# A change to a kernel

A Trainium2 kernel in raw Bass. Each change is traced through the code before it is run; then its result is given, and at the end why.

## The inputs

From the reference program:

~~~python
kernel_name = 'mk_hybrid_d1_jaxref_r8_3d8558'
~~~

The reference program's inputs, by name, type and shape:

~~~text
L0_attn_a_x: float32 [2, 2048, 128]
L0_attn_a_wq: float32 [1, 128, 128]
L0_attn_a_wk: float32 [1, 128, 128]
L0_attn_a_wv: float32 [1, 128, 128]
L0_attn_a_wo: float32 [1, 128, 128]
L0_attn_b_Wq: float32 [128, 1024]
L0_attn_b_Wk: float32 [128, 1024]
L0_attn_b_Wv: float32 [128, 1024]
L0_attn_b_Wf: float32 [128, 1024]
L0_attn_b_Wb: float32 [128, 16]
L0_attn_b_A_log: float32 [16]
L0_attn_b_dt_bias: float32 [1024]
L0_attn_b_Wg: float32 [128, 1024]
L0_attn_b_bg: float32 [1024]
L0_attn_b_Wo: float32 [1024, 128]
L0_attn_b_norm_w: float32 [64]
L0_ffn_W_r: float32 [128, 128]
L0_ffn_W_k: float32 [128, 128]
L0_ffn_W_v: float32 [128, 128]
L0_ffn_mu_r: float32 [128]
L0_ffn_mu_k: float32 [128]
~~~

## The kernel

This version passes the check below. Parts that the changes do not touch are left out, as marked.

~~~python
from contextlib import ExitStack
import numpy as np
import concourse.bass as bass
from concourse import mybir
F32 = mybir.dt.float32
F32R = mybir.dt.float32r
ALU = mybir.AluOpType
ACT = mybir.ActivationFunctionType
AX = mybir.AxisListType
P = 128
B, T, C = 2, 2048, 128
NT = T // P
GT = 4
G = GT * P
NG = T // G
H, D = 16, 64
HD = H * D
NP = H // 2
# ... lines 19 to 88 left out
def qkv_phase(nc, io, X, const, qk_hi, qk_lo, V):
    ctx = ExitStack()
    with ctx:
        sb = lambda name, shape, dt=F32: ctx.enter_context(nc.sbuf_tensor("qkv_" + name, shape, dt))
        sem = lambda name: ctx.enter_context(nc.semaphore("qkv_" + name))
        psum = lambda name: ctx.enter_context(nc.psum_tensor("qkv_" + name, [P, G], F32))
# ... lines 95 to 123 left out
        GROUPS = B * NG
# ... lines 125 to 128 left out
        def exists(g):
            return not isinstance(g.m, int) or 0 <= g.m < GROUPS
# ... lines 131 to 134 left out
        block = ctx.enter_context(nc.Block())
# ... lines 136 to 307 left out
def attention_phase(nc, io, X, const, qk_hi, qk_lo, V, w5_hi, w5_lo, ffn_weights, tables, next_norm):
    ctx = ExitStack()
    with ctx:
        sb = lambda name, shape, dt=F32: ctx.enter_context(nc.sbuf_tensor("at_" + name, shape, dt))
        sem = lambda name: ctx.enter_context(nc.semaphore("at_" + name))
# ... lines 313 to 315 left out
        PARTS = 10
        WIDTH = 5 * HD // (B * PARTS)
# ... lines 318 to 325 left out
        total = sb("total", [P, 2, 2])
        o_n = sb("o_n", [P, 2, P])
        oT = sb("oT", [P, 2, P])
        s_ps = ctx.enter_context(nc.psum_tensor("at_s_ps", [P, T], F32))
        t_ps = [ctx.enter_context(nc.psum_tensor(f"at_t_ps{k}", [P, G], F32)) for k in range(2)]
        o_ps = [ctx.enter_context(nc.psum_tensor(f"at_o_ps{k}", [P, G], F32)) for k in range(2)]
# ... lines 332 to 343 left out
        block = ctx.enter_context(nc.Block())
# ... lines 345 to 369 left out
        JOB = {job: k for k, job in enumerate(jobs)}
        def ring(b, job):
            k = JOB[job]
# ... lines 373 to 375 left out
        def copy_probs(eng, copy, b, n, j):
            k, before = ring(b, ("probs", n, j))
# ... lines 378 to 400 left out
        def _(eng):
# ... lines 402 to 411 left out
            def split_w5(b, k):
                eng.wait_ge(w5_loaded[k % 2], 16 * (b * (PARTS // 2) + k // 2 + 1))
                part = bass.ds((b * PARTS + k) * WIDTH, WIDTH)
                eng.tensor_copy(w5_hi[:, part], w5_raw[:, k % 2, :]).then_inc(w5_hi_done, 1)
                eng.wait_ge(w5_hi_done, b * PARTS + k + 1)
                eng.tensor_tensor(w5_lo[:, part], w5_raw[:, k % 2, :], w5_hi[:, part].bitcast(F32),
# ... lines 418 to 427 left out
        def _(eng):
# ... lines 429 to 445 left out
            def wait_bank(b, job):
                k, before = ring(b, job)
# ... lines 448 to 456 left out
            def values(b, n, j):
                N = b * NT + n
                k, before = ring(b, ("probs", n, j))
# ... lines 460 to 465 left out
                for t in range(min(GT, n + 1 - j * GT)):
# ... lines 467 to 471 left out
                    elif t == GT - 1:
# ... lines 473 to 477 left out
            def project_o(b, n):
                k, before = ring(b, ("oT", n, 0))
# ... lines 480 to 504 left out
        def _(eng):
# ... lines 506 to 521 left out
            def sum_rows(b, n):
                N = b * NT + n
                eng.wait_ge(exp_ready, b * BLK[NT] + BLK[n + 1] + CREDIT)
                eng.tensor_reduce(total[:, n % 2, 0:1], psums[:, n % 2, 0:blocks(n)], AX.X, ALU.add).then_inc(total_step, 1)
                eng.wait_ge(total_step, 2 * N + 1)
                eng.reciprocal(total[:, n % 2, 1:2], total[:, n % 2, 0:1]).then_inc(total_step, 1)
            def copy_oT(b, n):
                k, before = ring(b, ("oT", n, 0))
                eng.wait_ge(t_full[k], before + 1)
                eng.tensor_copy(oT[:, n % 2, :], t_ps[k][:, 0:P]).then_inc(t_read[k], 1)
            def residual(b, n):
                k, before = ring(b, ("wo", n, 0))
# ... lines 534 to 539 left out
            for b in range(B):
                maxima(b, 0)
                maxima(b, 1)
                for n in range(NT + 2):
# ... lines 544 to 556 left out
                    if b == B - 1 and n == NT - 2:
                        k, before = ring(b, ("wo", GT - 1, 0))
# ... lines 559 to 561 left out
        def _(eng):
            def exponentials(b, n):
                N = b * NT + n
                eng.wait_ge(ntop_step, 2 * N + 2)
                if n >= 2:
                    k, before = ring(b, ("probs", n - 2, blocks(n - 2) - 1))
# ... lines 568 to 574 left out
            def scale_o(b, n):
# ... lines 576 to 578 left out
                eng.activation(o_n[:, n % 2, :], o_ps[n % 2][:, 0:P], ACT.Copy, scale=total[:, n % 2, 1:2]).then_inc(o_ready, 1)
# ... lines 580 to 624 left out
def ffn_phase(nc, X, const, weights, norm, name, out=None, tables=None, next_norm=None):
    normed = 2
    wr, wk_hi, wk_lo, wv = weights.wr, weights.wk_hi, weights.wk_lo, weights.wv
    ctx = ExitStack()
    with ctx:
        sb = lambda what, shape, dt=F32: ctx.enter_context(nc.sbuf_tensor(name + what, shape, dt))
        sem = lambda what: ctx.enter_context(nc.semaphore(name + what))
        psum = lambda what: ctx.enter_context(nc.psum_tensor(name + what, [P, G], F32))
# ... lines 633 to 649 left out
        GROUPS = B * NG
# ... lines 651 to 654 left out
        def exists(g):
            return not isinstance(g.m, int) or 0 <= g.m < GROUPS
# ... lines 657 to 662 left out
        block = ctx.enter_context(nc.Block())
# ... lines 664 to 716 left out
        def _(eng):
# ... lines 718 to 734 left out
            def square(g):
# ... lines 736 to 739 left out
                eng.activation(k_act[:, g.b, :], k_pos[:, g.b, :], ACT.Square).then_inc(k_act_ready, 1)
            def slot(g):
# ... lines 742 to 746 left out
                if tables is not None and isinstance(g.m, int):
                    if g.m < 2:
                        tables.scalar_heads(eng, range(g.m * H // 2, (g.m + 1) * H // 2))
                    elif GROUPS - 2 <= g.m < GROUPS:
                        half = g.m - (GROUPS - 2)
                        tables.scalar_pairs(eng, range(half * NP // 2, (half + 1) * NP // 2))
                    elif g.m == GROUPS:
# ... lines 754 to 798 left out
PROJ = [("k", 0), ("k", 1), ("v", 0), ("v", 1), ("q", 0), ("q", 1), ("f", 0), ("f", 1), ("g", 0), ("g", 1)]
W = B * P
# ... lines 801 to 803 left out
def place_of(h):
    return (h % 2) * (NP // 2) + h // 4, slice((h // 2) % 2 * D, ((h // 2) % 2 + 1) * D)
def chunk(c):
    return slice(c * L, (c + 1) * L)
def w5_part(dst, w5, k):
    kind, half = PROJ[k // 2]
    if kind not in "fg":
        return dst, w5[:, k * HALF:(k + 1) * HALF]
    base, odd, part = PROJ.index((kind, 0)) * G, half, k % 2
    src = w5[:, base + part * G:base + (part + 1) * G].rearrange("c (j o d) -> c j o d", j=4, o=2)
    return dst.rearrange("c (j d) -> c j d", j=4), src[:, :, odd, :]
class Ring:
    def __init__(self, jobs, has, steps, banks):
        self.banks = banks
        self.place = {}
        had = [0] * banks
        for m in steps:
            for job in jobs:
                if has(m, job):
                    bank = len(self.place) % banks
                    self.place[m, job] = bank, had[bank]
                    had[bank] += 1
    def turn(self, m, job):
        return self.place[m, job]
class LinearTables:
    def __init__(self, io, const, sb, sem):
        self.io, self.const = io, const
        self.rate = sb("lt_rate", [P, H])
        self.rate_col = sb("lt_rate_col", [P, NP])
# ... lines 833 to 838 left out
    def make_room(self, nc, sb):
        with ExitStack() as whole:
            self.w_out = whole.enter_context(nc.sbuf_tensor("lt_w_out", [P, NP, P], F32))
        self.w_out_lo = sb("lt_w_out_lo", [P, NP, P], F32R)
        self.w_out_hi = sb("lt_w_out_hi", [P, NP, P], F32R)
        self.w_beta = sb("lt_w_beta", [P, H])
        self.norm_w = sb("lt_norm_w", [P, 1])
        self.bias_f = sb("lt_bias_f", [P, NP])
        self.bias_g = sb("lt_bias_g", [P, NP])
        self.decay = sb("lt_decay", [P, H, L])
        self.decay_q = sb("lt_decay_q", [P, NP, L])
        self.decay_k = sb("lt_decay_k", [P, H])
        self.decay_s = sb("lt_decay_s", [P, NP])
# ... lines 852 to 855 left out
        self.spread = sb("lt_spread", [P, NP, P], F32R)
        self.parts = sb("lt_parts", [P, B, P], F32R)
        self.state = sb("lt_state", [P, B, NP, D])
    def sync_rates(self, eng):
        src = self.io["a_log"].rearrange("(o n) -> o n", o=1).broadcast_to([P, H])
        eng.dma_start(self.rate[:, :], src).then_inc(self.rates_loaded, 16)
        for half in range(2):
            src = self.io["a_log_pairs"][half:half + 1, :].broadcast_to([D, NP])
            eng.dma_start(self.rate_col[half * D:(half + 1) * D, :], src).then_inc(self.rates_loaded, 16)
    LOADS = 15
    def sync(self, eng):
        io, loaded = self.io, self.loaded
        for half in range(2):
            rows = slice(half * D, (half + 1) * D)
            for odd in range(2):
                chunks = slice(odd * NP // 2, (odd + 1) * NP // 2)
                for row, where in (("dt_bias", self.bias_f), ("bg", self.bias_g)):
                    src = io[row].rearrange("(i h o d) -> d h o i", h=2, o=2, d=D)
                    eng.dma_start(where[rows, chunks], src[:, half, odd, :], allow_slow_non_contiguous=True).then_inc(loaded, 16)
                src = io["w_out"].rearrange("(i h o d) m -> d h o i m", h=2, o=2, d=D)
                eng.dma_start(self.w_out[rows, chunks, :], src[:, half, odd, :, :]).then_inc(loaded, 16)
# ... lines 877 to 879 left out
    def scalar_rates(self, eng):
# ... lines 881 to 883 left out
        for c in range(2):
            for where, at in ((self.lag, C_LAG), (self.strict, C_STRICT)):
                eng.activation(where[chunk(c), :], self.const[chunk(c), at + c * L:at + (c + 1) * L], ACT.Copy).then_inc(self.rate_step, 1)
# ... lines 887 to 898 left out
    def scalar_rest(self, eng):
        for c, left in enumerate((C_LAG + L, C_LEFT)):
            eng.activation(self.decay_k[chunk(c), :], self.rate[chunk(c), :], ACT.Exp,
                           scale=self.const[chunk(c), left:left + 1]).then_inc(self.decay_exp, 1)
# ... lines 903 to 915 left out
    def gpsimd_selectors(self, eng):
        eng.wait_ge(self.cleared, 7)
        for r in range(2):
            for low in range(2):
                rows = slice(low * D, (low + 1) * D)
# ... lines 921 to 934 left out
class LastFfn:
# ... lines 936 to 948 left out
    GROUPS = B * NG
# ... lines 950 to 1028 left out
    def square(self, eng, g):
# ... lines 1030 to 1034 left out
        eng.activation(self.k_act[:, g % 2, :], self.k_pos[:, g % 2, :], ACT.Square).then_inc(self.k_act_ready, 1)
    def clear(self, eng):
        eng.memset(self.xT[:, :, 0:1], 0.0).then_inc(self.set_up, 1)
    def low_part(self, eng, g):
        eng.wait_ge(self.hi_ready, g + 1)
        eng.tensor_tensor(self.x_lo[:, g % 2, :], self.xT[:, g % 2, :], self.x_hi[:, g % 2, :].bitcast(F32), ALU.subtract).then_inc(self.lo_ready, 1)
    def roots(self, eng, g):
        self.norm.inverse_roots(eng, Tile(0, g))
def linear_phase(nc, X, const, w5_hi, w5_lo, tables, norm, next_norm, weights, out):
    ctx = ExitStack()
    with ctx:
        sb = lambda what, shape, dt=F32: ctx.enter_context(nc.sbuf_tensor("la_" + what, shape, dt))
        sem = lambda what: ctx.enter_context(nc.semaphore("la_" + what))
        psum = lambda what: ctx.enter_context(nc.psum_tensor("la_" + what, [P, G], F32))
        w_beta, bias_f, bias_g = tables.w_beta, tables.bias_f, tables.bias_g
        decay, decay_q, decay_k, decay_s = tables.decay, tables.decay_q, tables.decay_k, tables.decay_s
        mhalf, ones, zeros, pick, spread = tables.mhalf, tables.ones, tables.zeros, tables.pick, tables.spread
        parts, state = tables.parts, tables.state
        ident = const[:, C_IDENT:C_IDENT + P]
        xn = norm.xn
        xT = sb("xT", [P, W])
        x_hi = sb("x_hi", [P, 2, W], F32R)
        x_lo = sb("x_lo", [P, 2, W], F32R)
        qT = sb("qT", [P, NP, W])
        f = sb("f", [P, NP, W])
        kT = sb("kT", [P, B, NP, P])
        qdT = sb("qdT", [P, B, NP, P])
# ... lines 1062 to 1067 stand in the diff
        u_hi = sb("u_hi", [P, NP, W], F32R)
        u_lo = sb("u_lo", [P, NP, W], F32R)
        sq_k = next_norm.xn[:, :, :].rearrange("p b g -> p (b g)")
        ssk = sb("ssk", [P, B * H])
# ... lines 1072 to 1081 stand in the diff
        s_ps = [psum(f"s_ps{c}") for c in range(2)]
        full, read = bank_sems(sem, "full", BANKS), bank_sems(sem, "read", BANKS)
        names = ("xt_ready xlo_ready beta_ready qsq_ready ksq_ready usq_ready ksq_summed ssk_ready coef_step vb_ready kd_ready "
                 "qd_first qd_second faded_first faded_second o_full u_ready ug_ready scale_step attended recalled w_hi_ready w_lo_ready "
                 "uhi_ready ulo_ready").split()
        s = {n: sem(n) for n in names}
        up_full, up_read = bank_sems(sem, "up_full", 2), bank_sems(sem, "up_read", 2)
        k, v = [None, None], [None, None]
        with ExitStack() as keys_and_values:
            for odd in range(2):
                for where, what in ((k, "k"), (v, "v")):
                    where[odd] = keys_and_values.enter_context(nc.sbuf_tensor(f"la_{what}{odd}", [P, B, HD], F32))
        ffn = LastFfn(nc, X, const, weights, next_norm, out,
                      lambda what, shape, dt=F32: ctx.enter_context(nc.sbuf_tensor("f2_" + what, shape, dt)),
                      lambda what: ctx.enter_context(nc.semaphore("f2_" + what)),
                      {"xt": s_ps[1], "k": s_ps[0], "r": o_ps[0], "o": o_ps[1]})
        def exists(m):
            return 0 <= m < NT
        def has(m, job):
            if job == "xt":
                return exists(m + 2)
            if job in ("su", "sT", "sB", "y", "yt") or job[0] == "b" and job != "be":
                return exists(m - 1)
            if job in ("be", "s00", "s01") or job[0] in "kqv":
                return exists(m + 1)
# ... lines 1107 to 1113 stand in the diff
        def free(eng, m, job):
            bank, before = ring.turn(m, job)
            if before:
                eng.wait_ge(read[bank], before)
            return bank
        def written(eng, m, job):
            bank, before = ring.turn(m, job)
            eng.wait_ge(full[bank], before + 1)
            return bank
        def taken(eng, m, job):
            bank, before = ring.turn(m, job)
            eng.wait_ge(read[bank], before + 1)
        def tile(b):
            return slice(b * P, (b + 1) * P)
        def part(b, c):
            return slice(b * P + c * L, b * P + (c + 1) * L)
        def by_head(ap):
            return ap.rearrange("p (h d) -> p h d", d=D)
        def over_d(ap):
            return ap.unsqueeze(2).broadcast_to([P, H, D])
        def two(bank):
            return ps[bank][:, :].rearrange("p (r t) -> p r t", r=2)
        def four(where):
            return where[:, :].rearrange("p (r t) -> p r t", r=4)
        def decay_queries(eng, m, b):
            taken(eng, m - 1, "q3")
            if m > 0:
                eng.wait_ge(s["o_full"], B * (m - 1) + b + 1)
            by_chunk = lambda ap: ap.rearrange("p r (c t) -> p r c t", c=2)
            eng.tensor_tensor(by_chunk(qdT[:, b, :, :]), by_chunk(qT[:, :, tile(b)]),
                              decay_q[:, :, :].unsqueeze(2).broadcast_to([P, NP, 2, L]), ALU.mult).then_inc(s["qd_second" if b else "qd_first"], 1)
        block = ctx.enter_context(nc.Block())
        @block.tensor
        def _(eng):
# ... lines 1148 to 1153 left out
            def betas(n):
                bank = free(eng, n - 1, "be")
# ... lines 1156 to 1164 left out
            def by_token(m, job):
                n, b, half = m + 1, int(job[1]) // 2, int(job[1]) % 2
                if job == "k0":
                    eng.wait_ge(s["xlo_ready"], n + 1)
                bank = free(eng, m, job)
                at = (AT_K if job[0] == "k" else AT_V) + half * G
                three(ps[bank][:, :], (x_hi[:, n % 2, tile(b)], x_lo[:, n % 2, tile(b)]),
                      (w5_hi[:, at:at + G], w5_lo[:, at:at + G])).then_inc(full[bank], 1)
            def by_feature(m, job):
                n = m + 1 if job[0] == "q" else m
                bank = free(eng, m, job)
                for r in range(2):
                    at = {"q": AT_Q, "f": AT_F, "g": AT_G}[job[0]] + (2 * int(job[1]) + r) * P
                    mm = three(ps[bank][:, r * W:(r + 1) * W], (w5_hi[:, at:at + P], w5_lo[:, at:at + P]),
                               (x_hi[:, n % 2, :], x_lo[:, n % 2, :]))
                mm.then_inc(full[bank], 1)
            def turn_k(m, b):
                for half in range(2):
                    taken(eng, m, f"k{2 * b + half}")
                banks = [free(eng, m, f"kT{2 * b + c}") for c in range(2)]
                for r in range(NP):
                    for c, bank in enumerate(banks):
                        mm = eng.transpose(ps[bank][:, r * L:(r + 1) * L], k[(m + 1) % 2][chunk(c), b, r * P:(r + 1) * P], ident[chunk(c), chunk(c)])
                        if r == NP - 1:
                            mm.then_inc(full[bank], 1)
            def scores(m, b):
                for job in ("kT2", "kT3") if b else ("kT0", "kT1", "q3"):
                    taken(eng, m - 1, job)
                at = scored(m, b)
                banks = [free(eng, at, f"s{b}{odd}") for odd in range(2)]
                for r in range(NP):
                    for c in range(2):
                        for odd, bank in enumerate(banks):
                            rows = slice(odd * D, (odd + 1) * D)
                            mm = eng.matmul(ps[bank][chunk(c), r * L:(r + 1) * L], kT[rows, b, r, chunk(c)], qT[rows, r, part(b, c)],
                                            start=True, stop=True)
                            if r == NP - 1 and c == 1:
                                mm.then_inc(full[bank], 1)
            def attend(m, b, turn):
                if turn == 0:
# ... lines 1205 to 1207 left out
                    for odd in range(2):
                        taken(eng, scored(m, b), f"s{b}{odd}")
                else:
                    eng.wait_ge(s["attended"], 2 * (B * m + b) + 1)
                for i in range(4):
                    for h in (4 * i, 4 * i + 1, 4 * i + 2, 4 * i + 3):
                        rows, own = place_of(h)[1], (turn + h) % 2
                        mm = eng.matmul(o_ps[h % 2][rows, part(i, own)], v[m % 2][chunk(own), b, h * D:(h + 1) * D], pT[chunk(own), h, :],
                                        start=(i == 0 and turn == 0), stop=False, skip_group_check=True)
                mm.then_inc(s["attended"], 1)
            def recall(m, b, c):
                if c == 0:
                    eng.wait_ge(s["attended"], 2 * (B * m + b + 1))
                    eng.wait_ge(s["qd_second" if b else "qd_first"], m + 1)
                    if m > 0:
                        eng.wait_ge(up_read[1], B * (m - 1) + b + 1)
                else:
                    eng.wait_ge(up_read[0], B * m + b + 1)
                for i in range(4):
                    for h in (4 * i, 4 * i + 3, 4 * i + 2, 4 * i + 1):
                        rows, own = place_of(h)[1], slice(h % 2 * D, (h % 2 + 1) * D)
                        mm = eng.matmul(o_ps[h % 2][rows, part(i, c)], state[own, b, h // 2, :], qdT[own, b, h // 2, chunk(c)],
                                        start=False, stop=True, skip_group_check=True)
                mm.then_inc(s["o_full" if c else "recalled"], 1)
            def update(*which):
                for m, b, c in which:
                    eng.wait_ge(s["kd_ready"], B * m + b + 1)
                    eng.wait_ge(s["vb_ready"], B * m + b + 1)
                    if m > 0 or b > 0:
                        eng.wait_ge(up_read[c], B * m + b)
                for h in range(H):
                    rows, cols = slice((h % 2) * D, (h % 2 + 1) * D), slice(h * D, (h + 1) * D)
                    for m, b, c in which:
                        mm = eng.matmul(s_ps[c][rows, (h // 2) * D:(h // 2 + 1) * D], k[m % 2][chunk(c), b, cols], v[m % 2][chunk(c), b, cols],
                                        start=True, stop=True)
                        if h == H - 1:
                            mm.then_inc(up_full[c], 1)
            def sum_squares(m, job):
                bank = free(eng, m, job)
# ... lines 1247 to 1260 stand in the diff
                bank = free(eng, m, "sT")
                for b in range(B):
                    mm = eng.transpose(ps[bank][:, tile(b)], total[:, tile(b)], ident)
                mm.then_inc(full[bank], 1)
            def turn_scales(m):
                eng.wait_ge(s["scale_step"], 3 * m)
                bank = free(eng, m, "sB")
                for b in range(B):
                    mm = eng.transpose(ps[bank][:, tile(b)], parts[:, b, :].bitcast(F32), ident)
                mm.then_inc(full[bank], 1)
            def spread_scales(m, j):
                if j == 0:
                    taken(eng, m, "sB")
                bank = free(eng, m, f"b{j}")
                for r in range(2):
                    mm = eng.matmul(ps[bank][:, r * W:(r + 1) * W], spread[:, 2 * j + r, :], scT[:, :], start=True, stop=True)
                mm.then_inc(full[bank], 1)
            def project_out(m):
                if m == 1:
                    eng.wait_ge(s["w_lo_ready"], 1)
                eng.wait_ge(s["ulo_ready"], 4 * m)
                bank = free(eng, m, "y")
                out = ps[bank][:, 0:W]
                for c in range(NP):
                    eng.matmul(out, tables.w_out_hi[:, c, :], u_hi[:, c, :], start=(c == 0), stop=False)
                    eng.matmul(out, tables.w_out_hi[:, c, :], u_lo[:, c, :], start=False, stop=False)
                    mm = eng.matmul(out, tables.w_out_lo[:, c, :], u_hi[:, c, :], start=False, stop=(c == NP - 1))
                mm.then_inc(full[bank], 1)
            def turn_y(m):
                taken(eng, m, "y")
                bank = free(eng, m, "yt")
                for b in range(B):
                    mm = eng.transpose(ps[bank][:, tile(b)], yT[:, tile(b)], ident)
                mm.then_inc(full[bank], 1)
            def step(m):
                prv, now, nxt = exists(m - 1), exists(m), exists(m + 1)
                if now:
                    by_feature(m, "f0")
                    by_feature(m, "f1")
# ... lines 1300 to 1305 stand in the diff
                if now:
                    by_feature(m, "f3")
                if nxt:
                    betas(m + 1)
                    by_token(m, "k0")
                    by_token(m, "k1")
                    by_token(m, "v0")
                    by_token(m, "v1")
                if now:
                    attend(m, 0, 0)
                if nxt:
                    turn_k(m, 0)
                if now:
                    attend(m, 0, 1)
                    scores(m, 1)
                    recall(m, 0, 0)
                if nxt:
                    by_token(m, "k2")
                    by_token(m, "k3")
# ... lines 1325 to 1331 stand in the diff
                elif now:
# ... lines 1333 to 1345 stand in the diff
                if prv:
                    project_out(m)
                if now:
                    by_feature(m, "g0")
                    by_feature(m, "g1")
                if prv:
                    turn_y(m)
                if now:
                    by_feature(m, "g2")
                    attend(m, 1, 0)
                if nxt:
                    turn_k(m, 1)
                if now:
                    attend(m, 1, 1)
                if nxt:
                    scores(m + 1, 0)
                if now:
                    recall(m, 1, 0)
                    by_feature(m, "g3")
                if exists(m + 2):
                    turn_x(m + 2)
                if m == LAST:
                    ffn.turn(eng, 1)
                if now:
                    recall(m, 1, 1)
                if now and nxt:
                    update((m, 1, 1), (m + 1, 0, 0))
# ... lines 1373 to 1376 left out
            sum_squares(NT, "su")
# ... lines 1378 to 1387 left out
                spread_scales(NT, j)
            ffn.keys(eng, 2)
            ffn.receptance(eng, 2)
            project_out(NT)
            ffn.values(eng, 1)
            ffn.values(eng, 2)
            turn_y(NT)
            ffn.receptance(eng, 3)
            ffn.keys(eng, 3)
            ffn.turn(eng, 4)
            ffn.values(eng, 3)
            for g in range(4, ffn.GROUPS):
                if g + 1 < ffn.GROUPS:
                    ffn.turn(eng, g + 1)
                ffn.receptance(eng, g)
                if g > 4:
                    ffn.values(eng, g - 1)
                ffn.keys(eng, g)
            ffn.values(eng, ffn.GROUPS - 1)
        @block.vector
        def _(eng):
            def decayed(m, b):
                if m > 0 or b > 0:
                    eng.wait_ge(s["attended"], 2 * (B * m + b))
                for odd in range(2):
                    bank = written(eng, scored(m, b), f"s{b}{odd}")
# ... lines 1414 to 1419 stand in the diff
                taken(eng, m - 1, "sq")
                bank = written(eng, m, "su")
                eng.tensor_tensor(total[:, :], ps[bank][:, 0:W], ssq[:, :], ALU.add).then_inc(read[bank], 1)
            def gather_totals(m):
                bank = written(eng, m, "sT")
                rows = ps[bank][:, 0:W].rearrange("p (q r) -> p q r", r=32)
                eng.tensor_copy(scale[:, :, :].rearrange("p b (j r) -> p (b j) r", r=4), rows[:, :, 0:4]).then_inc(read[bank], 1)
            def scale_u(m, j):
                eng.wait_ge(s["ug_ready"], B * m)
                bank = written(eng, m, f"b{j}")
                part = u[:, 2 * j:2 * j + 2, :]
                eng.tensor_tensor(part, two(bank), part, ALU.mult).then_inc(read[bank], 1)
            def low_u(m, j):
                eng.wait_ge(s["uhi_ready"], 4 * (m - 1) + j + 1)
                part = slice(2 * j, 2 * j + 2)
                eng.tensor_tensor(u_lo[:, part, :], u[:, part, :], u_hi[:, part, :].bitcast(F32), ALU.subtract).then_inc(s["ulo_ready"], 1)
            def sum_k(n, b):
                eng.wait_ge(s["ksq_ready"], B * n + b + 1)
                if b == 0 and n > 0:
                    eng.wait_ge(s["coef_step"], 3 * n)
                eng.tensor_reduce(ssk[:, b * H:(b + 1) * H], by_head(sq_k), AX.X, ALU.add).then_inc(s["ksq_summed"], 1)
            def guard_k(n):
                eng.wait_ge(s["ksq_summed"], B * (n + 1))
                eng.tensor_scalar(ssk[:, :], ssk[:, :], L2_EPS ** 2, 4.0, ALU.max, ALU.mult).then_inc(s["ssk_ready"], 1)
            def gate_o(m, b):
                eng.wait_ge(s["o_full"], B * m + b + 1)
                taken(eng, m, "f3")
                if b == 0 and m > 0:
                    eng.wait_ge(s["ulo_ready"], 4 * m)
                for odd in range(2):
                    part = slice(odd * NP // 2, (odd + 1) * NP // 2)
                    eng.scalar_tensor_tensor(u[:, part, tile(b)], f[:, part, tile(b)], 1.0, four(o_ps[odd]),
                                             ALU.add, ALU.mult).then_inc(s["u_ready"], 1)
            def gate_u(m, b):
                taken(eng, m, "g3")
# ... lines 1455 to 1457 left out
            def new_state(m, b, c):
                eng.wait_ge(up_full[c], B * m + b + 1)
                if c == 0:
                    eng.wait_ge(s["recalled"], B * m + b + 1)
                eng.wait_ge(s["faded_second" if c else "faded_first"], B * m + b + 1)
                eng.tensor_tensor(state[:, b, :, :], s_ps[c][:, :].rearrange("p (r e) -> p r e", r=NP), faded[:, b, :, :],
                                  ALU.add).then_inc(up_read[c], 1)
            def residual(m):
                bank = written(eng, m, "yt")
                xs = X[:, :, :].rearrange("p (b t) c -> p b t c", b=B)[:, :, m - 1:m, :]
                ys = ps[bank][:, 0:W].rearrange("p (b t c) -> p b t c", b=B, t=1)
                eng.tensor_tensor(xs, ys, xs, ALU.add).then_inc(read[bank], 1)
            def normalize(n):
                written(eng, n - 4, "xt")
                norm.normalize(eng, Tile(0, n))
            def split_w_out():
                eng.wait_ge(s["w_hi_ready"], 1)
                eng.tensor_tensor(tables.w_out_lo[:, :, :], tables.w_out[:, :, :], tables.w_out_hi[:, :, :].bitcast(F32),
                                  ALU.subtract).then_inc(s["w_lo_ready"], 1)
            def split_w_out():
                eng.wait_ge(s["w_hi_ready"], 1)
                eng.tensor_tensor(tables.w_out_lo[:, :, :], tables.w_out[:, :, :], tables.w_out_hi[:, :, :].bitcast(F32),
                                  ALU.subtract).then_inc(s["w_lo_ready"], 1)
            def step(m):
                prv, now, nxt = exists(m - 1), exists(m), exists(m + 1)
                if prv and now:
# ... lines 1484 to 1489 stand in the diff
                if now:
                    decay_queries(eng, m, 1)
                if now and exists(m + 2):
                    normalize(m + 2)
                if m == LAST:
                    ffn.moments(eng, 2)
                    ffn.moments(eng, 3)
# ... lines 1497 to 1503 stand in the diff
                    new_state(m, 0, 1)
                if prv:
                    for j in range(4):
                        scale_u(m, j)
                    for j in range(4):
                        low_u(m, j)
                if nxt:
                    sum_k(m + 1, 1)
                    guard_k(m + 1)
                if m == LAST - 1:
                    ffn.normalize(eng, 0)
                    ffn.normalize(eng, 1)
                if now:
                    gate_o(m, 0)
                if m >= -1 and exists(m + 3):
                    norm.moments(eng, Tile(0, m + 3))
                if m == LAST - 2:
                    ffn.moments(eng, 0)
                    ffn.moments(eng, 1)
                if prv:
                    residual(m)
                if m == LAST:
                    ffn.normalize(eng, 2)
                if now:
                    new_state(m, 1, 0)
                if nxt:
                    decayed(m + 1, 0)
                if now:
# ... lines 1532 to 1545 left out
                low_u(NT, j)
            ffn.moments(eng, 4)
            ffn.output(eng, 1)
            ffn.normalize(eng, 4)
            ffn.moments(eng, 5)
            residual(NT)
            ffn.normalize(eng, 5)
            taken(eng, NT, "yt")
            ffn.moments(eng, 6)
            ffn.output(eng, 2)
            ffn.output(eng, 3)
            ffn.normalize(eng, 6)
            ffn.moments(eng, 7)
            ffn.output(eng, 4)
            ffn.normalize(eng, 7)
            for g in range(5, ffn.GROUPS):
                ffn.output(eng, g)
        @block.scalar
        def _(eng):
            def silu_token(m, job):
                n, b, half = m + 1, int(job[1]) // 2, int(job[1]) % 2
                if exists(m - 1):
                    eng.wait_ge(up_full[1], B * (m - 1) + b + 1)
                bank = written(eng, m, job)
                where = k if job[0] == "k" else v
                eng.activation(where[n % 2][:, b, half * G:(half + 1) * G], ps[bank][:, :], ACT.Silu).then_inc(read[bank], 1)
            def silu_q(m, j):
# ... lines 1573 to 1579 stand in the diff
                where, bias = (f, bias_f) if kind == "f" else (gate, bias_g)
                if j == 0 and m > 0:
                    if kind == "f":
                        eng.wait_ge(s["u_ready"], 2 * B * m)
                    else:
                        eng.wait_ge(s["ug_ready"], B * m)
                        written(eng, m, "y")
                bank = written(eng, m, f"{kind}{j}")
                for r in range(2):
                    c = 2 * j + r
                    act = eng.activation(where[:, c, :], ps[bank][:, r * W:(r + 1) * W], ACT.Tanh, bias=bias[:, c:c + 1], scale=0.5)
# ... lines 1591 to 1598 stand in the diff
                eng.wait_ge(tables.w_ready, 1)
                eng.activation(tables.w_out_hi[:, :, :], tables.w_out[:, :, :], ACT.Copy).then_inc(s["w_hi_ready"], 1)
            def copy_kT(m, j):
                b, c = j // 2, j % 2
                bank = written(eng, m, f"kT{j}")
                eng.activation(kT[:, b, :, chunk(c)], ps[bank][:, :].rearrange("p (r t) -> p r t", r=NP), ACT.Copy).then_inc(read[bank], 1)
            def copy_scales(m):
                bank = written(eng, m, "sB")
                eng.activation(scT[:, :], ps[bank][:, 0:W], ACT.Copy).then_inc(read[bank], 1)
            def copy_y(m):
                bank = written(eng, m, "y")
                eng.activation(yT[:, :], ps[bank][:, 0:W], ACT.Copy).then_inc(read[bank], 1)
            def copy_x(n):
                if n > 0:
                    eng.wait_ge(s["xlo_ready"], n)
                    written(eng, n - 2, "be")
                bank = written(eng, n - 2, "xt")
                eng.activation(xT[:, :], ps[bank][:, 0:W], ACT.Copy).then_inc(s["xt_ready"], 1)
                eng.activation(x_hi[:, n % 2, :], ps[bank][:, 0:W], ACT.Copy).then_inc(read[bank], 1)
            def beta_tanh(n):
                if n > 0:
                    eng.wait_ge(s["coef_step"], 3 * n)
                bank = written(eng, n - 1, "be")
                eng.activation(beta[:, :], ps[bank][:, 0:B * H], ACT.Tanh, scale=0.5).then_inc(read[bank], 1)
            def square_k(n, b):
                taken(eng, n - 1, f"k{2 * b + 1}")
# ... lines 1625 to 1641 stand in the diff
                if prv:
                    square_u(m - 1, 1)
                if now:
                    for j in range(4):
                        gates(m, "f", j)
                if nxt:
# ... lines 1648 to 1662 stand in the diff
                    square_k(m + 1, 0)
# ... lines 1664 to 1682 stand in the diff
                    ffn.copy_x(eng, 0)
                if prv:
                    copy_y(m)
                if now:
                    square_u(m, 0)
                    for j in range(3):
                        gates(m, "g", j)
                if nxt:
                    copy_kT(m, 2)
                    copy_kT(m, 3)
                if now:
                    gates(m, "g", 3)
                if exists(m + 2):
                    copy_x(m + 2)
                if m == LAST:
                    ffn.copy_x(eng, 1)
            for m in STEPS[:-1]:
                step(m)
            square_u(LAST, 1)
            ffn.square(eng, 0)
            ffn.copy_x(eng, 2)
            ffn.tanh(eng, 0)
            ffn.square(eng, 1)
            ffn.tanh(eng, 1)
            ffn.copy_x(eng, 3)
            copy_scales(NT)
            for j in range(4):
# ... lines 1710 to 1722 left out
        def _(eng):
            def low_x(n):
                eng.wait_ge(s["xt_ready"], n + 1)
                taken(eng, n - 2, "xt")
                if n > 1:
                    written(eng, n - 2, "g3")
                eng.tensor_tensor(x_lo[:, n % 2, :], xT[:, :], x_hi[:, n % 2, :].bitcast(F32), ALU.subtract).then_inc(s["xlo_ready"], 1)
            def coefficients(n):
                taken(eng, n - 1, "be")
# ... lines 1732 to 1738 left out
            def weigh_v(n, b):
                eng.wait_ge(s["coef_step"], 3 * (n + 1))
                taken(eng, n - 1, f"v{2 * b}")
                taken(eng, n - 1, f"v{2 * b + 1}")
                own = by_head(v[n % 2][:, b, :])
                eng.tensor_tensor(own, own, over_d(coef[:, b * H:(b + 1) * H]), ALU.mult).then_inc(s["vb_ready"], 1)
            def decay_keys(n, b):
                eng.wait_ge(s["ksq_ready"], B * n + b + 1)
                for half in range(2):
                    written(eng, n - 1, f"kT{2 * b + half}")
                own = by_head(k[n % 2][:, b, :])
                eng.tensor_tensor(own, own, over_d(decay_k[:, :]), ALU.mult).then_inc(s["kd_ready"], 1)
            def fade(m, b, c):
                if c > 0:
                    eng.wait_ge(up_read[0], B * m + b + 1)
                elif m > 0:
                    eng.wait_ge(up_read[1], B * (m - 1) + b + 1)
                over_e = decay_s[:, :].unsqueeze(2).broadcast_to([P, NP, D])
                eng.tensor_tensor(faded[:, b, :, :], state[:, b, :, :], over_e, ALU.mult).then_inc(s["faded_second" if c else "faded_first"], 1)
            def invert_totals(m):
                taken(eng, m, "sT")
# ... lines 1760 to 1766 left out
            def step(m):
                prv, now, nxt = exists(m - 1), exists(m), exists(m + 1)
                if now:
                    decay_queries(eng, m, 0)
                if now and exists(m + 2):
# ... lines 1772 to 1774 left out
                if prv:
                    invert_totals(m)
                if now and nxt:
                    decay_keys(m, 1)
                if now and nxt:
                    fade(m, 0, 1)
                if now:
# ... lines 1782 to 1785 left out
                if nxt:
# ... lines 1787 to 1791 left out
                if now and nxt:
# ... lines 1793 to 1820 left out
def build(nc, io, out):
    ctx = ExitStack()
    with ctx:
        sb = lambda name, shape, dt=F32: ctx.enter_context(nc.sbuf_tensor(name, shape, dt))
# ... lines 1825 to 1828 left out
        sem = lambda name: ctx.enter_context(nc.semaphore(name))
# ... lines 1830 to 1832 left out
        with ExitStack() as attention:
            qk_hi = attention.enter_context(nc.sbuf_tensor("qk_hi", [P, 2 * B * T], F32R))
            qk_lo = attention.enter_context(nc.sbuf_tensor("qk_lo", [P, 2 * B * T], F32R))
            V = attention.enter_context(nc.sbuf_tensor("V", [P, B * NT, C], F32))
# ... lines 1837 to 1843 left out
def constants():
# ... lines 1845 to 1853 left out
    half = C // 2
    freqs = np.power(np.float32(ROTARY_BASE), -np.arange(half, dtype=np.float32) / np.float32(half)).astype(np.float32)
# ... lines 1856 to 1858 left out
def kernel(**inputs):
# ... lines 1860 to 1867 left out
    arrays = {
# ... lines 1869 to 1876 left out
        "w5": np.concatenate([big[kind][:, half * G:(half + 1) * G] for kind, half in PROJ], axis=1),
# ... lines 1878 to 1881 left out
        "a_log_pairs": a["L0_attn_b_A_log"].reshape(NP, 2).T,
# ... lines 1883 to 1892 left out
~~~

## The check

Each version is built for the chip and then run in the instruction-level simulator with its race detector on. The run must end, and the outputs must be finite and agree with the reference within bounds. A version can fail by a data race, a semaphore race, a deadlock, NaN or inf, wrong values, a read of memory that it has not written, or a refusal by the build. The simulator fills memory that was never written with NaN and refuses most reads of bytes that still belong to an earlier tile. The race detector takes semaphore waits and drains, with what follows from them, as order. Queue order serves between TensorE's matmuls and transposes, except in the row-tile case below; on another engine it does not order a compute instruction's write after an earlier compute instruction's read, whatever the distance. It also counts as data races, when nothing orders them, two engines on one PSUM bank and 32-partition quadrant, reads included; two matmuls from different row tiles of one tiling mode into one bank and quadrant; and two Pool instructions in which different Q7 cores both read or both write the same 16 partitions, the cores being counted from each operand's start partition. A wait on an engine's compute instruction covers its earlier compute instructions. Most reads of SBUF or PSUM bytes last written under another tensor's name are refused, padding included.

## Change 1, to the kernel above

~~~diff
--- before.py
+++ after.py
@@ -1062,6 +1062,7 @@
         pT = sb("pT", [P, H, L])
         faded = sb("faded", [P, B, NP, D])
         u = sb("u", [P, NP, W])
+        sq_q = sb("sq_q", [P, NP, W])
         with ExitStack() as before_scaling:
             sq = before_scaling.enter_context(nc.sbuf_tensor("la_sq", [P, NP, W], F32))
             gate = before_scaling.enter_context(nc.sbuf_tensor("la_gate", [P, NP, W], F32))
@@ -1072,10 +1073,12 @@
         beta = sb("beta", [P, B * H])
         coef = sb("coef", [P, B * H])
         ssq = sb("ssq", [P, W])
-        total = sb("total", [P, W])
+        with ExitStack() as before_scales:
+            total = before_scales.enter_context(nc.sbuf_tensor("la_total", [P, W], F32))
+        with ExitStack() as before_output:
+            scT = before_output.enter_context(nc.sbuf_tensor("la_scT", [P, W], F32R))
+        yT = sb("yT", [P, W])
         scale = sb("scale", [P, B, H])
-        scT = sb("scT", [P, W], F32R)
-        yT = sb("yT", [P, W])
         BANKS = 4
         ps = [psum(f"ps{r}") for r in range(BANKS)]
         o_ps = [psum(f"o_ps{r}") for r in range(2)]
@@ -1107,7 +1110,7 @@
             return exists(m)
         STEPS = range(-2, NT + 1)
         LAST = NT - 1
-        ring = Ring(("f0 f1 su f2 sT f3 be k0 k1 v0 v1 kT0 kT1 s10 s11 k2 k3 sq sB b0 b1 b2 b3 v2 v3 q0 q1 q2 q3 y g0 g1 yt g2 "
+        ring = Ring(("f0 f1 su sq f2 sT f3 be k0 k1 v0 v1 kT0 kT1 s10 s11 k2 k3 sB v2 b0 b1 b2 b3 v3 q0 q1 q2 q3 y g0 g1 yt g2 "
                      "kT2 kT3 s00 s01 g3 xt").split(), has, STEPS, BANKS)
         def scored(m, b):
             return m - 1 if b == 0 else m
@@ -1247,14 +1250,14 @@
                 if job == "sq":
                     if m == 0:
                         eng.wait_ge(tables.ones_set, 10)
-                    eng.wait_ge(s["qsq_ready"], 2 * (m + 1))
+                    eng.wait_ge(s["qsq_ready"], m + 1)
                 else:
                     eng.wait_ge(s["usq_ready"], B * m)
                 for r in range(2):
                     for quad in range(4):
                         chunk = 2 * quad + r if job == "sq" else 4 * r + quad
                         mm = eng.matmul(ps[bank][32 * quad:32 * (quad + 1), 0:W], pick[:, r if job == "sq" else 2 + r, :],
-                                        sq[:, chunk, :], start=(r == 0), stop=(r == 1))
+                                        (sq_q if job == "sq" else sq)[:, chunk, :], start=(r == 0), stop=(r == 1))
                 mm.then_inc(full[bank], 1)
             def turn_totals(m):
                 taken(eng, m, "su")
@@ -1300,6 +1303,7 @@
                 if prv:
                     sum_squares(m, "su")
                 if now:
+                    sum_squares(m, "sq")
                     by_feature(m, "f2")
                 if prv:
                     turn_totals(m)
@@ -1325,7 +1329,6 @@
                 if m == 0:
                     update((m, 0, 0))
                 if now:
-                    sum_squares(m, "sq")
                     recall(m, 0, 1)
                 if now and nxt:
                     update((m, 0, 1), (m, 1, 0))
@@ -1333,13 +1336,15 @@
                     update((m, 1, 0))
                 if prv:
                     turn_scales(m)
+                if nxt:
+                    by_token(m, "v2")
+                if prv:
                     for j in range(4):
                         spread_scales(m, j)
                 if m == LAST:
                     eng.wait_ge(up_read[1], B * LAST)
                     ffn.turn(eng, 0)
                 if nxt:
-                    by_token(m, "v2")
                     by_token(m, "v3")
                     for j in range(4):
                         by_feature(m, f"q{j}")
@@ -1414,6 +1419,8 @@
                     eng.tensor_tensor(pT[:, odd::2, :], ps[bank][:, :].rearrange("p (r t) -> p r t", r=NP), decay[:, odd::2, :],
                                       ALU.mult).then_inc(read[bank], 1)
             def guard_q(m):
+                if m > 0:
+                    taken(eng, m, "su")
                 bank = written(eng, m, "sq")
                 eng.tensor_scalar(ssq[:, :], ps[bank][:, 0:W], L2_EPS ** 2, 256 * RMS_EPS, ALU.max, ALU.mult).then_inc(read[bank], 1)
             def add_totals(m):
@@ -1484,6 +1491,9 @@
                     new_state(m - 1, 1, 1)
                 if prv:
                     add_totals(m)
+                if now:
+                    guard_q(m)
+                if prv:
                     gather_totals(m)
                     gate_u(m - 1, 0)
                     gate_u(m - 1, 1)
@@ -1497,7 +1507,6 @@
                 if now:
                     decayed(m, 1)
                     new_state(m, 0, 0)
-                    guard_q(m)
                 if nxt:
                     sum_k(m + 1, 0)
                 if now and nxt:
@@ -1573,7 +1582,7 @@
                 if j == 0 and exists(m):
                     eng.wait_ge(s["qd_first"], m + 1)
                     eng.wait_ge(s["qd_second"], m + 1)
-                    eng.wait_ge(s["qsq_ready"], 2 * (m + 1))
+                    eng.wait_ge(s["qsq_ready"], m + 1)
                 bank = written(eng, m, f"q{j}")
                 eng.activation(qT[:, 2 * j:2 * j + 2, :], two(bank), ACT.Silu).then_inc(read[bank], 1)
             def gates(m, kind, j):
@@ -1591,8 +1600,6 @@
                 act.then_inc(read[bank], 1)
             def high_u(m, j):
                 taken(eng, m, f"b{j}")
-                if j == 0 and exists(m):
-                    written(eng, m, "sq")
                 part = slice(2 * j, 2 * j + 2)
                 eng.activation(u_hi[:, part, :], u[:, part, :], ACT.Copy).then_inc(s["uhi_ready"], 1)
             def high_w_out():
@@ -1625,17 +1632,15 @@
                 if n > 0 or b > 0:
                     eng.wait_ge(s["ksq_summed"], B * n + b)
                 eng.activation(sq_k, k[n % 2][:, b, :], ACT.Square).then_inc(s["ksq_ready"], 1)
-            def square_q(m, half):
-                if half == 0 and m > 0:
-                    written(eng, m, "su")
-                part = slice(half * NP // 2, (half + 1) * NP // 2)
-                eng.activation(sq[:, part, :], qT[:, part, :], ACT.Square).then_inc(s["qsq_ready"], 1)
+            def square_q(n):
+                taken(eng, n - 1, "q3")
+                if n > 0:
+                    written(eng, n - 1, "sq")
+                eng.activation(sq_q[:, :, :], qT[:, :, :], ACT.Square).then_inc(s["qsq_ready"], 1)
             def square_u(m, b):
                 eng.wait_ge(s["u_ready"], 2 * (B * m + b + 1))
                 if b == 0 and m > 0:
                     written(eng, m, "y")
-                elif b == 0:
-                    written(eng, m, "sq")
                 eng.activation(sq[:, :, tile(b)], u[:, :, tile(b)], ACT.Square).then_inc(s["usq_ready"], 1)
             def step(m):
                 prv, now, nxt = exists(m - 1), exists(m), exists(m + 1)
@@ -1648,15 +1653,11 @@
                     beta_tanh(m + 1)
                     silu_token(m, "k0")
                     silu_token(m, "k1")
-                if now:
-                    square_q(m, 0)
                 if nxt:
                     silu_token(m, "v0")
                     silu_token(m, "v1")
                     copy_kT(m, 0)
                     copy_kT(m, 1)
-                if now:
-                    square_q(m, 1)
                 if nxt:
                     silu_token(m, "k2")
                     silu_token(m, "k3")
@@ -1664,19 +1665,18 @@
                 if prv:
                     copy_scales(m)
                 if nxt:
+                    silu_token(m, "v2")
                     square_k(m + 1, 1)
                 if prv:
                     high_u(m, 0)
                     high_u(m, 1)
-                if nxt:
-                    silu_token(m, "v2")
-                if prv:
                     high_u(m, 2)
                     high_u(m, 3)
                 if nxt:
                     silu_token(m, "v3")
                     for j in range(4):
                         silu_q(m, j)
+                    square_q(m + 1)
                 if m == -1:
                     high_w_out()
                 if m == LAST:
~~~

### Trace

1. Hunks in order.
- Allocation: new SBUF `sq_q` [P, NP, W] F32, 8 x 256 x 4 = 8192 bytes per partition.
- `total`, `scT`, `yT`, 1024 bytes each: `total` and `scT` each sit in an ExitStack that closes at once, so the three share one 1 KiB place. `scale` now follows.
- Ring: `sq` moves to after `su`, and `v2` to before `b0`. Four banks.
- Tensor: `sum_squares` waits `qsq_ready` at `m + 1` and reads `sq_q` for job `sq`. Its call moves between `su` and `f2`. `by_token(m, "v2")` moves before `spread_scales`.
- Vector: `guard_q` gains `taken(eng, m, "su")` and moves between `add_totals` and `gather_totals`.
- Scalar: `silu_q` waits `m + 1`. `high_u` loses `written "sq"`. `square_q(n)` is one instruction after the `silu_q` calls. `square_u` loses its b == 0, m == 0 wait. `silu_token "v2"` moves before `square_k(m + 1, 1)`.

2. Space. Growth is 8192 - 2048 = 6144 bytes per partition. X, const, the norm buffers and the LastFfn buffers are left out, so no total can be formed. This stays a residual risk, not a finding.

3. Does tensor issue order still equal ring order? In a full step the calls give f0 f1 su sq f2 sT f3 be k0 k1 v0 v1 kT0 kT1 s10 s11 k2 k3 sB v2 b0 b1 b2 b3 v3 q0..q3 y g0 g1 yt g2 kT2 kT3 s00 s01 g3 xt. That is the new string, 40 jobs. At m = 0, without `prv`, it is f0 f1 sq f2 f3 be ..., k3 v2 v3, and `has` drops the same jobs. At LAST it is f0 f1 su sq f2 sT f3 s10 s11 sB b0..b3 y g0 g1 yt g2 g3, again matching. Each bank alternates write and read strictly by `free`, so `full` and `read` counts cannot be met by another job's increment.

4. Can the moved jobs close a cycle? Full step, indices from 0: sq(3) needs the read of the previous step's xt, made by scalar `copy_x` in that step. f3(6) needs su read by `add_totals`. be(7) needs sq read by `guard_q`, which comes right after `add_totals` and before `gather_totals`, and waits only for su's read and sq's write. sT(5) needs `taken su` and f1's read, neither of which depends on be. k1(9) needs sT read by `gather_totals`. No cycle there.

5. Later jobs: v2(19) needs s11(15) read by `decayed(m, 1)`. On vector that stands before `scale_u`, and the waits printed ahead of it concern earlier jobs. b0 needs sB taken: scalar does k2, k3, `square_k(m+1, 0)`, `copy_scales`. b2(22) needs sB's read. b3(23) needs v2 read: `silu_token v2` is now directly after `copy_scales`, ahead of every `high_u`. Had it stayed between `high_u` 1 and 2 it would also have drained. `square_k(m+1, 1)` waits `ksq_summed` B*n + 1 from `sum_k(m+1, 0)`, which vector issues before `scale_u`. `high_u(m, 3)` needs b3 read by `scale_u`, which does not need v3 or q. v3(24) needs b0's read. It closes.

6. First trip, m = 0: the last jobs of step -1 are kT3 s00 s01 xt. f0 waits kT3, f1 waits s00, and sq waits s01, read by `decayed(0, 0)` in vector's step -1. k0 (index 6) waits sq's read by `guard_q(0)`, the first vector work printed for step 0. At LAST, s10 (index 7) waits sq's read, b3 waits sB's. Both close. The `ones_set` wait of 10 is now met sooner; its increments are left out, and nothing printed makes them depend on tensor's step 0.

7. `sq_q`: who writes before the read? In step -1 `square_q(0)` follows `silu_q(-1, 0..3)`, and `taken(eng, n - 1, "q3")` waits for the q3 activation, which covers the three before it. `qsq_ready` becomes 1, and sq(0) waits for 1. Middle, m = 5: `square_q(5)` in step 4 makes 6, and sq(5) waits 6. Last, m = 15: 16 increments, wait 16. Step 15 has no `nxt`, so none follows. The write covers all 2048 columns, under its own name.

8. Is `sq_q` overwritten while read? `square_q(n)` waits `written(n - 1, "sq")`, the completed matmuls of tile n - 1. Is `qT` overwritten while squared? `silu_q(m, 0)` waits `qsq_ready` at m + 1, that is `square_q(m)`. At m = -1 the guard `exists(m)` skips it, and no square exists. Closed.

9. `ssq`: `add_totals(m)` must read the value of `guard_q(m - 1)`, and `guard_q(m)` now comes after it. `taken(m - 1, "sq")` orders the read after the write. `taken(m, "su")` is the increment of `add_totals(m)` itself, so the overwrite waits for the read. `guard_q(0)` needs none. `add_totals(1)` pairs u of tile 0 with q of tile 0, as it should. The drain at NT finds `ssq` from `guard_q(15)`.

10. The shared kilobyte. `total` over `yT`: does `add_totals(m)` wait for `turn_y(m - 1)`? Vector's `residual(m - 1)` in the previous step waits `written "yt"`, after those transposes; this holds from m = 2 on, for m = NT too, and at m = 1 no `yT` exists. `turn_y` took `y`, so `copy_y`'s write is ordered as well.

11. `scT` over `total`: `copy_scales(m)` waits `written "sB"`, and these transposes follow those of `turn_totals(m)` on tensor, which took `su`. The Trainium skill's TensorE page has matmuls start and complete in program order. `yT` over `scT`: `copy_y(m)` waits `written "y"`, after all `spread_scales(m, j)`. Each name is written whole before its read: `total[:, :]`, `scT[:, :]`, `yT[:, :]`, gated by `taken` of su, sB and y. No stale name is read.

12. `sq` and `u_hi` share bytes. `high_u(m, 0)` writes `u_hi` after `taken b0`; b0's matmul follows su(m), the only remaining reader of `sq`. The lost wait guarded only the q squares. `square_u(0, 0)` at m = 0 has no earlier reader of `sq`. For m > 0 `written "y"` covers both su(m) and `project_out(m)`. `square_u(m, 1)` follows on scalar after that wait. Closed.

13. Removed waits as side cover: does `silu_token` or `copy_kT` lean on `square_q`'s old `written "su"`? `k` and `v` are guarded by `up_full[1]` and their bank. `kT` is guarded by its own full count, after `scores` on tensor. `gate_o` writes `u` after `ulo_ready` 4m. `silu_token v2` writes v with b = 1 after `up_full[1]` reaches B*(m-1) + 2. None leans on it.

14. Legality: `sq_q` is F32 in SBUF as `sq` was, the moving operand keeps its 256 columns, and the Square activation of 2048 elements is far below the Trainium skill's 64K bound for ScalarE from SBUF.

15. Weighing: no race, count fault, cycle or stale name was found. The riskiest access is `add_totals` writing `total` over `yT`, closed by `written(eng, m, "yt")` in the previous step's `residual`. The unseen SBUF total, 6 KiB larger, and the unseen `ones_set` increments are the remaining doubt. The forecast is a pass.

Verdict before the run: it passes the check (chance of passing: 84 in 100).

### Result

The version passed the check. It also gave the right result on a Trainium2 chip.

## Why change 1 passed

A near version failed with a data race:

~~~text
RaceCondition: Single-core race (core 0)
READ(la_qT) without proper synchronization with prior op WRITE(la_qT) which is Activation instruction #337, but this READ is only synchronized with Activation instructions through #336.
Prior Instruction I-14592 : ACT Activation wait:S[la_full0]>=4 out=[dt.float32@la_qT_set:[[2048, 128], [1, 512]]] in=[dt.float32@la_ps0_set:[[512, 128], [1, 512]], 0, 1, 0] func=ActivationFunctionType.Silu  update:S[la_read0]++1
Current Instruction I-14599 : ACT Activation out=[dt.float32@la_sq_q_set:[[2048, 128], [1, 2048]]] in=[dt.float32@la_qT_set:[[2048, 128], [1, 2048]], 0, 1, 0] func=ActivationFunctionType.Square  update:S[la_qsq_ready]++1
~~~

From that version to this one:

~~~diff
--- before.py
+++ after.py
@@ -1063,8 +1063,8 @@
         faded = sb("faded", [P, B, NP, D])
         u = sb("u", [P, NP, W])
+        sq_q = sb("sq_q", [P, NP, W])
         with ExitStack() as before_scaling:
             sq = before_scaling.enter_context(nc.sbuf_tensor("la_sq", [P, NP, W], F32))
             gate = before_scaling.enter_context(nc.sbuf_tensor("la_gate", [P, NP, W], F32))
-        sq_q = sb("sq_q", [P, NP, W])
         u_hi = sb("u_hi", [P, NP, W], F32R)
         u_lo = sb("u_lo", [P, NP, W], F32R)
@@ -1420,4 +1420,6 @@
                                       ALU.mult).then_inc(read[bank], 1)
             def guard_q(m):
+                if m > 0:
+                    taken(eng, m, "su")
                 bank = written(eng, m, "sq")
                 eng.tensor_scalar(ssq[:, :], ps[bank][:, 0:W], L2_EPS ** 2, 256 * RMS_EPS, ALU.max, ALU.mult).then_inc(read[bank], 1)
@@ -1632,4 +1634,5 @@
                 eng.activation(sq_k, k[n % 2][:, b, :], ACT.Square).then_inc(s["ksq_ready"], 1)
             def square_q(n):
+                taken(eng, n - 1, "q3")
                 if n > 0:
                     written(eng, n - 1, "sq")
~~~

`square_q(n)` now runs on the scalar queue directly after the four `silu_q` activations that write `qT`, and it reads all 2048 columns. Queue order does not make those results visible to the next activation. The line that does is `taken(eng, n - 1, "q3")`: it waits for the q3 activation's own increment, and by the check's rule a wait on an instruction covers the earlier ones, so q0 to q2 are included.

The near version lacks that line. At n = 0 its `if n > 0` guard skips `written(eng, n - 1, "sq")` too, so the Square has no wait there.

The message names I-14592, a Silu writing 512 columns from `la_ps0` after `S[la_full0]>=4`. Counting the ring from xt of step -2 (place 0), q0 of step -1 is place 12: bank 0, with three earlier turns, so the wait is for 4. The reader I-14599 is the Square into `la_sq_q` with no wait, synchronized only through #336 while the write is #337. This is tile 0's q0 activation against `square_q(0)`.

The rule comes from the message. The Trainium skill's VectorE page supports it in kind, with stale same-engine reads measured, one of them for a ScalarE accumulator output. Whether the near version gives wrong values on a chip is not run.

The trace in hindsight. The forecast was right. Step 7 decided it: it quotes the wait on q3, notes that it covers the three activations before it, and follows `qsq_ready` from 1 to 16. Recounting gives the same ring of 40 jobs, bank predecessors, 16 squares and 6144 bytes of growth. Step 2 left the SBUF total open, and step 6 the `ones_set` increments, both on left-out lines; the pass settles both. Step 15 ranked `total` over `yT` as the riskiest access. It is closed by the line quoted there, while the place where the near version broke is the one in step 7.

To carry over. When a ScalarE instruction is moved directly behind the activations that write its input, look for a semaphore wait on the last of those writers, and check that it also runs on the first trip, where guards such as `if n > 0` drop the others.
